# A change to a kernel

A Trainium2 kernel in Tile for eight cores. Each change is traced through the code before it is run; then its result is given, and at the end why.

## The inputs

From the reference program:

~~~python
kernel_name = 'mk_adj_ffn_d2_adj_r2_ffb9df'
~~~

The reference program's inputs, by name, type and shape, before any split over the cores:

~~~text
x: bfloat16 [2048, 128]
adj: bfloat16 [2048, 2048]
L0_gnn_W: bfloat16 [128, 128]
L0_gnn_bias: bfloat16 [128]
L0_gnn_b: bfloat16 [1]
L0_ffn_gate_w: bfloat16 [128, 16]
L0_ffn_gate_b: bfloat16 [16]
L0_ffn_w1: bfloat16 [16, 128, 256]
L0_ffn_w2: bfloat16 [16, 128, 256]
L0_ffn_w3: bfloat16 [16, 256, 128]
L1_gnn_W1: bfloat16 [64, 128]
L1_gnn_W2: bfloat16 [64, 64]
L1_gnn_W3: bfloat16 [64, 128]
L1_gnn_U1: bfloat16 [2, 128, 128]
L1_gnn_U2: bfloat16 [2, 128, 128]
L1_gnn_ln_g: bfloat16 [128]
L1_gnn_ln_b: bfloat16 [128]
L1_ffn_Wr: bfloat16 [128, 8]
L1_ffn_br: bfloat16 [8]
L1_ffn_W1: bfloat16 [8, 128, 256]
L1_ffn_b1: bfloat16 [8, 256]
L1_ffn_W2: bfloat16 [8, 256, 128]
L1_ffn_b2: bfloat16 [8, 128]
L1_ffn_gamma: bfloat16 [128]
L1_ffn_beta: bfloat16 [128]
~~~

## The kernel

This version passes the check below. Parts that the changes do not touch are left out, as marked.

~~~python
import math
from contextlib import ExitStack
import concourse.bass as bass
from concourse import mybir
from concourse.masks import make_identity
F = mybir.ActivationFunctionType
A = mybir.AluOpType
AX = mybir.AxisListType
BF = mybir.dt.bfloat16
F32 = mybir.dt.float32
PSUM = bass.MemoryType.PSUM
GROUPS = [list(range(8))]
NB = 16
ROWS = ("core_a", "core_b", "hbm")
EPS = 1e-5
N_BISECT = 8
RANGE = 2304.0
def input_shard_spec():
    return {"adj": (ROWS, None)}
def kernel(tc, ins, outs):
    nc = tc.nc
    out = outs[0]
    ins = {k: h[tuple(slice(None) for _ in h.shape)] for k, h in ins.items()}
    v, s, g, pe, sy = nc.vector, nc.scalar, nc.gpsimd, nc.tensor, nc.sync
    es = ExitStack()
    with es:
        const = es.enter_context(tc.tile_pool(name="const", bufs=1))
        act = es.enter_context(tc.tile_pool(name="act", bufs=1))
        wk = es.enter_context(tc.tile_pool(name="wk", bufs=2))
        sm = es.enter_context(tc.tile_pool(name="sm", bufs=3))
        s0es = ExitStack()
        es.enter_context(s0es)
        s0 = s0es.enter_context(tc.tile_pool(name="s0", bufs=1))
        pid = sy.partition_id()
        x_all = s0.tile([128, 8, 2, 128], BF, name="x_all")
# ... lines 36 to 38 left out
        x_own = act.tile([128, 2, 128], BF, name="x_own")
# ... lines 40 to 43 left out
        adj = s0.tile([128, 2, 2048], BF, name="adj")
        sy.dma_start(out=adj[:], in_=ins["adj"].rearrange("(p a) j -> p a j", a=2))
        def load(name, shape, ap, eng=sy):
            t = const.tile(shape, BF, name=name)
            eng.dma_start(out=t[:], in_=ap)
            return t
        b0 = load("b0", [128, 1], ins["L0_gnn_b"].partition_broadcast(128))
        W0 = load("W0", [128, 128], ins["L0_gnn_W"])
        bias0 = load("bias0", [128, 128], ins["L0_gnn_bias"].partition_broadcast(128))
        gw = load("gw", [128, 16], ins["L0_ffn_gate_w"])
        gb = load("gb", [1, 16], ins["L0_ffn_gate_b"].unsqueeze(0))
        w1 = load("w1", [128, 16, 256], ins["L0_ffn_w1"].rearrange("e d h -> d e h"))
        w2 = load("w2", [128, 16, 256], ins["L0_ffn_w2"].rearrange("e d h -> d e h"))
# ... lines 57 to 64 left out
        Wr = load("Wr", [128, 8], ins["L1_ffn_Wr"])
        br = load("br", [1, 8], ins["L1_ffn_br"].unsqueeze(0))
        F1 = load("F1", [128, 8, 256], ins["L1_ffn_W1"].rearrange("e d f -> d e f"))
        F2 = load("F2", [128, 8, 2, 128], ins["L1_ffn_W2"].rearrange("e (p q) o -> p e q o", q=2))
# ... lines 69 to 71 left out
        f1r = s0.tile([128, 8, 256], BF, name="f1r")
        sy.dma_start(out=f1r[:], in_=ins["L1_ffn_W1"][:, 0, :].partition_broadcast(128))
        g.tensor_tensor(F1[:], F1[:], f1r[:], A.subtract)
        sy.dma_start(out=F1[0:1], in_=ins["L1_ffn_b1"].unsqueeze(0))
        ident = const.tile([128, 128], BF, name="ident")
        make_identity(nc, ident[:])
        identf = const.tile([128, 128], F32, name="identf")
        v.tensor_copy(identf[:], ident[:])
        ones_row = const.tile([1, 256], BF, name="ones_row")
        v.memset(ones_row[:], 1.0)
        mhalf = const.tile([128, 2], F32, name="mhalf")
        v.memset(mhalf[:], -0.5)
        Ghi = const.tile([128, 128], BF, name="Ghi")
        Glo = const.tile([128, 128], BF, name="Glo")
        WT = const.tile([128, 5, 128], BF, name="WT")
        adjT = act.tile([128, NB, 2, 128], BF, name="adjT")
        x1 = act.tile([128, 2, 128], F32, name="x1")
        x2 = act.tile([128, 2, 128], F32, name="x2")
        x3 = act.tile([128, 2, 128], F32, name="x3")
        def ln_stats(src, n, tag):
            st = sm.tile([128, n, 6], F32, name="st_" + tag)
            mv = sm.tile([128, n, 2], F32, name="mv_" + tag)
            for k in range(n):
                v.bn_stats(st[:, k, :], src[:, k, :])
                v.bn_aggr(mv[:, k, :], st[:, k, :])
            return mv
        def layernorm2(src, dst_fn, tag):
            mv = ln_stats(src, 2, tag)
            ve = sm.tile([128, 2], F32, name="ve_" + tag)
            v.tensor_scalar(ve[:], mv[:, :, 1], EPS, None, A.add)
            rs = sm.tile([128, 2], F32, name="rs_" + tag)
            g.tensor_tensor(rs[:], ve[:], mhalf[:], A.pow)
            for a in range(2):
                v.tensor_scalar(dst_fn(a), src[:, a, :], mv[:, a, 0:1], rs[:, a : a + 1], A.subtract, A.mult)
        with ExitStack() as ph:
            p_tr = ph.enter_context(tc.tile_pool(name="p_tr", bufs=2, space=PSUM))
            p_s = ph.enter_context(tc.tile_pool(name="p_s", bufs=2, space=PSUM))
            p_acc = ph.enter_context(tc.tile_pool(name="p_acc", bufs=1, space=PSUM))
            wk0 = ph.enter_context(tc.tile_pool(name="wk0", bufs=2))
# ... lines 111 to 113 left out
            sdo = sm.tile([128, 2], F32, name="sdo")
            s.activation(sdo[:], mvo[:, :, 1], F.Sqrt, scale=128.0)
            ve = s0.tile([128, NB], F32, name="ve_all")
            v.tensor_scalar(ve[:], mv[:, :, 1], EPS, None, A.add)
            sd = sm.tile([128, 2, NB], F32, name="sd")
            s.activation(sd[:, 1, :], mv[:, :, 1], F.Sqrt, scale=128.0)
            s.activation(sd[:, 0, :], ve[:], F.Sqrt)
            rro = sm.tile([128, 2], F32, name="rro")
            v.reciprocal(rro[:], sdo[:])
            xno = wk.tile([128, 2, 128], BF, name="xno")
            for a in range(2):
                v.tensor_scalar(xno[:, a, :], x_own[:, a, :], mvo[:, a, 0:1], rro[:, a : a + 1], A.subtract, A.mult)
            rr = sm.tile([128, 2, NB], F32, name="rr")
            v.reciprocal(rr[:, 1], sd[:, 1])
            x0W = s0.tile([128, NB, 132], BF, name="x0W")
            g.memset(x0W[:, :, 128:132], 1.0)
            xn = s0.tile([128, NB, 128], BF, name="xn")
# ... lines 131 to 133 left out
            cr = sm.tile([128, NB], F32, name="cr")
            v.tensor_tensor(cr[:], rr[:, 0], sd[:, 1], A.mult)
            b8 = const.tile([128, 1], F32, name="b8")
            v.tensor_scalar(b8[:], b0[:], 0.125, None, A.mult)
            xb1 = wk.tile([128, 2, 128], F32, name="xb1")
            g.tensor_tensor(xb1[:], x_own[:], bias0[:].unsqueeze(1).to_broadcast([128, 2, 128]), A.add)
            adjr = adj[:].rearrange("q c (r p a) -> q c r a p", r=8, a=2)
            for k4 in range(4):
                pt = p_tr.tile([128, 4, 2, 128], BF, name="pt")
# ... lines 143 to 147 left out
            ptw = p_tr.tile([128, 8, 128], BF, name="pt")
# ... lines 149 to 151 left out
            xnT = s0.tile([128, NB, 128], BF, name="xnT")
            xnoT = wk.tile([128, 2, 128], BF, name="xnoT")
            pt = p_tr.tile([128, 4, 2, 128], BF, name="pt")
# ... lines 155 to 157 left out
            o_ps = [p_acc.tile([128, 132], F32, name=f"o_ps{a}") for a in range(2)]
            xno_flat = xnoT[:].rearrange("p a q -> p (a q)")
            for k4 in range(4):
                pt = p_tr.tile([128, 4, 128], BF, name="pt")
# ... lines 162 to 164 left out
                sp = p_s.tile([128, 4, 256], F32, name="sp")
                for kk in range(4):
                    pe.matmul(sp[:, kk, :], lhsT=xnT[:, k4 * 4 + kk, :], rhs=xno_flat, start=True, stop=True)
                th = wk0.tile([128, 4, 256], F32, name="th")
                s.activation(th[:], sp[:], F.Tanh, scale=b8[:, 0:1])
                ex = wk0.tile([128, 4, 256], BF, name="ex")
                s.activation(ex[:], th[:], F.Exp, scale=8.0)
                pw = p_tr.tile([128, 4, 128], F32, name="pt")
# ... lines 173 to 177 left out
                am = wk0.tile([128, 4, 2, 128], BF, name="am")
# ... lines 179 to 191 left out
            for a in range(2):
                rz = sm.tile([128, 1], F32, name="rz")
                v.reciprocal(rz[:], o_ps[a][:, 128:129])
                v.scalar_tensor_tensor(x1[:, a, :], o_ps[a][:, 0:128], rz[:, 0:1], xb1[:, a, :], A.mult, A.add)
            ptw = p_tr.tile([128, 8, 128], BF, name="pt")
# ... lines 197 to 199 left out
            tps = p_tr.tile([64, 128], F32, name="pt")
            pe.matmul(tps[:], lhsT=A2[:], rhs=A3[:], start=True, stop=True)
            Thi = wk.tile([64, 128], BF, name="Thi")
            Tlo = wk.tile([64, 128], BF, name="Tlo")
            v.tensor_copy(Thi[:], tps[:])
            v.tensor_tensor(Tlo[:], tps[:], Thi[:], A.subtract)
            gps = p_tr.tile([128, 128], F32, name="pt")
# ... lines 207 to 211 left out
        with ExitStack() as ph:
            p_h = ph.enter_context(tc.tile_pool(name="p_h", bufs=2, space=PSUM))
            p_m = ph.enter_context(tc.tile_pool(name="p_m", bufs=2, space=PSUM))
            p_o = ph.enter_context(tc.tile_pool(name="p_o", bufs=1, space=PSUM))
            wk1 = ph.enter_context(tc.tile_pool(name="wk1", bufs=3))
            lg = p_m.tile([128, 2, 16], F32, name="m")
# ... lines 218 to 221 left out
            xl = wk.tile([128, 2, 128], BF, name="xl")
            layernorm2(x1, lambda a: xl[:, a, :], "f0")
            pt = p_m.tile([128, 2, 128], BF, name="m")
            for a in range(2):
                pe.transpose(pt[:, a, :], xl[:, a, :], ident[:])
            xlT = act.tile([128, 256], BF, name="xlT")
            v.tensor_copy(xlT[:], pt[:].rearrange("p a q -> p (a q)"))
            m8 = sm.tile([128, 2, 8], F32, name="gm8")
# ... lines 230 to 233 left out
            gd = sm.tile([128, 2], F32, name="gd")
            v.tensor_tensor(gd[:], m8[:, :, 0], m8[:, :, 1], A.subtract)
            gt = sm.tile([128, 2], F32, name="gt")
            s.activation(gt[:], gd[:], F.Tanh, scale=0.5)
            g2 = sm.tile([128, 2], F32, name="g2")
            v.tensor_scalar(g2[:], gt[:], -0.5, 0.5, A.mult, A.add)
            DA = sm.tile([128, 2, 16], F32, name="DA")
            DB = sm.tile([128, 2, 16], F32, name="DB")
            D = wk.tile([128, 2, 16], BF, name="D")
            for a in range(2):
                v.tensor_scalar(DB[:, a, :], lg[:, a, :], m8[:, a, 0:1], gt[:, a : a + 1], A.is_ge, A.mult)
            for a in range(2):
                v.tensor_scalar(DA[:, a, :], lg[:, a, :], m8[:, a, 1:2], g2[:, a : a + 1], A.is_ge, A.mult)
            v.tensor_tensor(D[:], DA[:], DB[:], A.add)
            po = p_o.tile([128, 2, 128], F32, name="po")
            def expert_out(e, hd):
                for a in range(2):
                    for q in range(2):
                        pe.matmul(
                            po[:, a, :], lhsT=hd[:, q, a * 128 : a * 128 + 128], rhs=w3[:, e, q, :],
                            start=(e == 0 and q == 0 and a == 0), stop=(e == 15 and q == 1 and a == 1),
                        )
            pend = []
            for e2 in range(8):
                dps = p_m.tile([128, 2, 256], F32, name="m")
                for ee in range(2):
                    e = 2 * e2 + ee
                    for a in range(2):
                        pe.matmul(
                            dps[:, ee, a * 128 : a * 128 + 128],
                            lhsT=D[:, a, e : e + 1].to_broadcast([128, 128]), rhs=ident[:], start=True, stop=True,
                        )
                Db = wk1.tile([128, 2, 256], BF, name="Db")
                s.copy(Db[:], dps[:])
                xs = wk1.tile([128, 2, 256], BF, name="xs")
                v.tensor_tensor(xs[:], Db[:], xlT[:].unsqueeze(1).to_broadcast([128, 2, 256]), A.mult)
                for ee in range(2):
                    e = 2 * e2 + ee
                    h1 = p_h.tile([128, 2, 256], F32, name="h1")
                    h2 = p_h.tile([128, 2, 256], F32, name="h2")
                    for q in range(2):
                        pe.matmul(h1[:, q, :], lhsT=w1[:, e, q::2], rhs=xlT[:], start=True, stop=True)
                    for q in range(2):
                        pe.matmul(h2[:, q, :], lhsT=w2[:, e, q::2], rhs=xs[:, ee, :], start=True, stop=True)
                    sl = wk1.tile([128, 2, 256], BF, name="sl")
                    s.activation(sl[:], h1[:], F.Silu)
                    hd = wk1.tile([128, 2, 256], BF, name="hd")
                    v.tensor_tensor(hd[:], h2[:], sl[:], A.mult)
                    pend.append((e, hd))
                    if len(pend) > 1:
                        expert_out(*pend.pop(0))
            expert_out(*pend.pop(0))
            junk = sm.tile([128, 1], F32, name="junk0")
            s.activation(junk[:], sl[:, 0, 0:1], F.Exp)
            for a in range(2):
                v.tensor_tensor(x2[:, a, :], po[:, a, :], x1[:, a, :], A.add)
        with ExitStack() as ph:
            p_f = ph.enter_context(tc.tile_pool(name="p_f", bufs=2, space=PSUM))
            s2 = ph.enter_context(tc.tile_pool(name="s2", bufs=1))
            def send(cc, n, dst, src):
                inc = cc.remote_dma_broadcast_einops(dst, src, remote_sem=cc.sems[n], repeat="R p c -> S p R c")
                cc.wait_inc(cc.sems[n], inc, acquire=[dst])
            def transpose_own(src, dst, copy):
                pt = p_f.tile([128, 2, 128], BF, name="pf")
                for a in range(2):
                    pe.transpose(pt[:, a, :], src[:, a, 0:128], ident[:])
                copy(dst[:], pt[:].rearrange("p a q -> p (a q)"))
            zero8 = const.tile([128, 8], F32, name="zero8")
            v.memset(zero8[:], 0.0)
            Xo = [act.tile([128, 264], BF, name=f"Xo{k}") for k in range(2)]
            Xfo = [act.tile([128, 264], BF, name=f"Xfo{k}") for k in range(2)]
            XoT = [act.tile([128, 256], BF, name=f"XoT{k}") for k in range(2)]
            XfT = [act.tile([128, 256], BF, name=f"XfT{k}") for k in range(2)]
            Xg0 = s2.tile([128, 8, 264], BF, name="Xg0")
            Xfg = s2.tile([128, 8, 264], BF, name="Xfg")
            XTg = [s2.tile([128, 2, 8, 128], BF, name=f"XTg{k}") for k in range(2)]
            XU = s2.tile([128, NB, 132], BF, name="XU")
            hh0 = s2.tile([128, 2, 128], F32, name="hh0")
            hh = s2.tile([128, 2, 128], F32, name="hh")
            def r3(t):
                return t[:].rearrange("p (a c) -> p a c", a=2)
            for t in Xo[:1] + Xfo[:1]:
                g.memset(r3(t)[:, :, 128:132], 1.0)
            g.memset(XU[:, :, 128:132], 1.0)
            layernorm2(x2, lambda a: r3(Xo[0])[:, a, 0:128], "g")
            PTs = [s2.tile([128, 256], BF, name=f"PT{k}") for k in range(2)]
            def flip(step, a):
                pt = p_f.tile([128, 128], BF, name="pf")
                pe.transpose(pt[:], r3(Xo[step])[:, a, 0:128], ident[:])
                v.tensor_copy(XoT[step][:, a * 128 : a * 128 + 128], pt[:])
            def project(step, a):
                c = slice(a * 128, a * 128 + 128)
                pp = p_f.tile([128, 128], F32, name="pf")
                pe.matmul(pp[:], lhsT=Ghi[:], rhs=XoT[step][:, c], start=True, stop=False)
                pe.matmul(pp[:], lhsT=Glo[:], rhs=XoT[step][:, c], start=False, stop=True)
                v.tensor_copy(PTs[step][:, c], pp[:])
            rdeg = act.tile([128, 2], F32, name="rdeg")
            def propagate_f(step, src_g, src_own):
                sg = src_g[:].rearrange("p r (a c) -> p (r a) c", a=2)
                so = r3(src_own)
                pf = {}
                def piece(a, k4):
                    def run():
                        if k4 == 0:
                            pf[a] = p_f.tile([128, 132], F32, name="pf")
                            pe.matmul(pf[a][:, 0:129], lhsT=ident[:], rhs=so[:, a, 0:129], start=True, stop=False)
                        for k in range(4 * k4, 4 * k4 + 4):
                            pe.matmul(pf[a][:, 0:129], lhsT=adjT[:, k, a, :], rhs=sg[:, k, 0:129], start=False, stop=(k == NB - 1))
                        if k4 == 3:
                            if step == 0:
                                v.reciprocal(rdeg[:, a : a + 1], pf[a][:, 128:129])
                            s.activation(r3(Xfo[step])[:, a, 0:128], pf[a][:, 0:128], F.Copy, scale=rdeg[:, a : a + 1])
                    return run
                return [piece(a, k4) for a in range(2) for k4 in range(4)] + [
                    lambda: transpose_own(r3(Xfo[step]), XfT[step], s.copy)
                ]
            def attention(step, xg, finale, early, pe_fill):
                xt = XTg[step][:].rearrange("d a r c -> d (a r c)")
                PT = PTs[step]
                ET = s2.tile([128, 2, NB, 128], BF, name="ET")
                Es = [s2.tile([128, 2048], BF, name=f"E{a}") for a in range(2)]
                Z, T, t8, t, e8s = ([None, None] for _ in range(5))
                fill = []
                with tc.tile_pool(name=f"p_S{step}", bufs=3, space=PSUM, reuse_waits="tile") as p_S:
                    for a in range(2):
                        m24 = sm.tile([128, 24], F32, name=f"m24{a}")
                        parts = []
                        for h in range(2):
                            c0 = h * 1024
                            if a == 0 or h == 0:
                                parts.append((p_S.tile([128, 1024], F32, name="S"), c0, 1024))
                            else:
                                parts += [(p_f.tile([128, 512], F32, name="pf"), c0 + 512 * q, 512) for q in range(2)]
                        for n, (sp, c0, w) in enumerate(parts):
                            for q in range(0, w, 512):
                                pe.matmul(sp[:, q : q + 512], lhsT=PT[:, a * 128 : a * 128 + 128], rhs=xt[:, c0 + q : c0 + q + 512], start=True, stop=True)
                            v.max(m24[:, n * 8 : n * 8 + 8], sp[:])
                        m8 = sm.tile([128, 8], F32, name=f"m8{a}")
                        v.max(m8[:], m24[:, 0 : 8 * len(parts)])
                        nm = sm.tile([128, 1], F32, name=f"nm{a}")
                        v.tensor_scalar(nm[:], m8[:, 0:1], -1.0, None, A.mult)
                        zz = sm.tile([128, 3], F32, name=f"zz{a}")
                        e8s[a] = sm.tile([128, 8], BF, name=f"e8{a}")
                        for n, (sp, c0, w) in enumerate(parts):
                            s.activation(Es[a][:, c0 : c0 + w], sp[:], F.Exp, bias=nm[:, 0:1], accum_out=zz[:, n : n + 1])
                        s.activation(e8s[a][:], m8[:], F.Exp, bias=nm[:, 0:1])
                        Z[a] = sm.tile([128, 1], F32, name=f"Z{a}")
                        v.tensor_reduce(Z[a][:], zz[:, 0 : len(parts)], AX.X, A.add)
                        t[a] = sm.tile([128, 1], F32, name=f"t{a}")
                        v.tensor_scalar(t[a][:], Z[a][:], 0.1 / 2048 * math.sqrt(RANGE), None, A.mult)
                        T[a] = sm.tile([128, 1], F32, name=f"T{a}")
                        v.tensor_scalar(T[a][:], Z[a][:], 0.9, None, A.mult)
                        t8[a] = sm.tile([128, 1], F32, name=f"t8{a}")
                        fill += eight_boundary(a, e8s[a], T[a], t8[a])
                    early(e8s[1])
                    for a in range(2):
                        for h in range(2):
                            pt = p_S.tile([128, 8, 128], BF, name="S")
                            for kk in range(8):
                                k = h * 8 + kk
                                pe.transpose(pt[:, kk, :], Es[a][:, k * 128 : k * 128 + 128], ident[:])
                            if a == 0 or h == 0:
                                v.tensor_copy(ET[:, a, h * 8 : h * 8 + 8, :], pt[:])
                            else:
                                s.copy(ET[:, a, h * 8 : h * 8 + 8, :], pt[:])
                with tc.tile_pool(name=f"p_B{step}", bufs=2, space=PSUM, reuse_waits="tile") as p_B:
                    def spread(tb):
                        pb = p_B.tile([128, 8, 128], BF, name="tb")
                        pe.transpose(pb[:, 0, :], tb[:, 0:1].to_broadcast([128, 128]), ident[:])
                        return pb
                    Tb, dgs, Ms, acc, mts, dns = {}, {}, {}, {}, {}, {}
                    def begin(a):
                        tb = sm.tile([128, 1], BF, name=f"tb{a}")
                        v.tensor_copy(tb[:], t[a][:])
                        Tb[a] = spread(tb)
                    def probe(a, b0, b1):
                        if b0 == 0:
                            Ms[a] = wk.tile([128, NB, 128], BF, name=f"M{a}")
                            dgs[a] = p_B.tile([128, 128], F32, name="m")
                        v.tensor_tensor(
                            Ms[a][:, b0:b1, :], ET[:, a, b0:b1, :],
                            Tb[a][:, 0, :].unsqueeze(1).to_broadcast([128, b1 - b0, 128]), A.is_gt,
                        )
                        for b in range(b0, b1):
                            pe.matmul(dgs[a][:], lhsT=Ms[a][:, b, :], rhs=ET[:, a, b, :], start=(b == 0), stop=(b == NB - 1))
                    def finish(a, k):
                        r = RANGE ** (0.5 ** (k + 2))
                        last = k + 1 == N_BISECT
                        Fk = sm.tile([128, 1], F32, name=f"Fk{a}")
                        up = sm.tile([128, 1], F32, name=f"up{a}")
                        told = t[a]
                        def mass():
                            dummy = wk.tile([128, 128], BF, name="dummy")
                            v.scalar_tensor_tensor(dummy[:], dgs[a][:], 1.0, ident[:], A.mult, A.mult, accum_out=Fk[:])
                            if last:
                                c = RANGE ** -(0.5 ** (N_BISECT + 1)) * (1.0 - 2.0**-8)
                                v.tensor_scalar(told[:], told[:], c, None, A.mult)
                        def decide():
                            v.tensor_scalar(up[:], Fk[:], T[a][:, 0:1], r - 1.0 / r, A.is_ge, A.mult)
                        def move():
                            if not last:
                                tb = sm.tile([128, 1], BF, name=f"tb{a}")
                                v.scalar_tensor_tensor(tb[:], up[:], 1.0 / r, told[:], A.add, A.mult)
                                Tb[a] = spread(tb)
                            t[a] = sm.tile([128, 1], F32, name=f"t{a}")
                            v.scalar_tensor_tensor(t[a][:], up[:], 1.0 / r, told[:], A.add, A.mult)
                        return [mass, decide, move]
                    def mask(a):
                        th = sm.tile([128, 1], F32, name=f"th{a}")
                        Mi = wk.tile([128, 2048], BF, name=f"M{a}")
                        mts[a] = []
                        def half(h):
                            c = slice(h * 1024, h * 1024 + 1024)
                            v.tensor_scalar(Mi[:, c], Es[a][:, c], th[:, 0:1], None, A.is_gt)
                            mt = p_B.tile([128, 8, 128], BF, name="mt" if a == 0 else "tb")
                            for kk in range(8):
                                k = h * 8 + kk
                                pe.transpose(mt[:, kk, :], Mi[:, k * 128 : k * 128 + 128], ident[:])
                            mts[a].append(mt)
# ... lines 453 to 457 left out
                    def apply(a, b0, b1):
                        if b0 == 0:
                            acc[a] = p_B.tile([128, 132], F32, name="m")
                        AT = wk.tile([128, 8, 128], BF, name="AT")
                        h = b0 // 8
                        n = b1 - b0
                        v.tensor_tensor(AT[:, 0:n], mts[a][h][:, b0 - 8 * h : b1 - 8 * h], ET[:, a, b0:b1, :], A.mult)
                        for k in range(b0, b1):
                            pe.matmul(acc[a][:, 0:129], lhsT=AT[:, k - b0, :], rhs=xg(k), start=(k == 0), stop=(k == NB - 1))
                    def close(a):
                        dn = sm.tile([128, 1], F32, name=f"dn{a}")
                        return [
                            lambda: v.scalar_tensor_tensor(dn[:], Z[a][:], 1e-12, acc[a][:, 128:129], A.mult, A.max),
                            lambda: v.reciprocal(dn[:], dn[:]),
                        ] + finale(a, acc[a], dn)
                    def run(*lists):
                        for n in range(max(map(len, lists))):
                            for one in lists:
                                if n < len(one):
                                    one[n]()
                    L = N_BISECT - 1
# ... lines 479 to 481 left out
                    with tc.manual_schedule(engines={mybir.EngineType.PE, mybir.EngineType.DVE}):
                        begin(0)
                        for n, (a, k) in enumerate(seq):
# ... lines 485 to 487 left out
                            if prev and prev[0] == a:
                                run(finish(*prev), fill[:2])
                                del fill[:2]
                                prev = None
                            if prev:
                                two = fill[:2]
                                del fill[:2]
                                c = 10 if two else 9
                                probe(a, 0, c)
                                run(finish(*prev), two or [lambda: probe(a, 9, 11)])
                                probe(a, 10 if two else 11, 16)
                            else:
                                probe(a, 0, 8)
                                probe(a, 8, 16)
                            for one in pe_fill.get(n, ()):
                                one()
                        m0 = mask(0)
                        m0[0]()
# ... lines 506 to 510 left out
                        f1[2]()
                        apply(0, 0, 8)
                        probe(1, 0, 8)
                        apply(0, 8, 16)
                        probe(1, 8, 16)
                        f1, c0 = finish(1, L) + mask(1), close(0)
                        run(f1[:3], c0[:3])
                        f1[3]()
                        f1[4]()
                        run(c0[3:], f1[5:])
                        apply(1, 0, 8)
                        apply(1, 8, 12)
                        apply(1, 12, 16)
                        run(close(1))
                assert not fill
            def eight_boundary(a, e8, T, t8):
                ef = sm.tile([128, 8], F32, name=f"ef{a}")
                cs = sm.tile([128, 8], F32, name=f"cs{a}")
                pre = sm.tile([128, 8], F32, name=f"pre{a}")
                done = sm.tile([128, 1], F32, name=f"done{a}")
                return [
                    lambda: v.tensor_copy(ef[:], e8[:]),
                    lambda: v.tensor_tensor_scan(cs[:], ef[:], zero8[:], 0.0, A.add, A.add),
                    lambda: v.tensor_tensor(pre[:], cs[:], ef[:], A.subtract),
                    lambda: v.tensor_scalar(done[:], cs[:, 7:8], T[:, 0:1], 1.0 - 2.0**-8, A.is_ge, A.mult),
                    lambda: v.tensor_scalar(pre[:], pre[:], T[:, 0:1], 4.0, A.is_ge, A.mult),
                    lambda: v.tensor_tensor(pre[:], pre[:], ef[:], A.add),
                    lambda: v.tensor_reduce(t8[:], pre[:], AX.X, A.min),
                    lambda: v.tensor_tensor(t8[:], t8[:], done[:], A.mult),
                ]
            for a in range(2):
                flip(0, a)
            with tc.collective(
                replica_groups=GROUPS, shared_outs=[XTg[0][:, 0], XTg[0][:, 1], Xg0[:]], sems=3
            ) as cc:
                send(cc, 0, XTg[0][:, 0], XoT[0][:, 0:128])
                send(cc, 1, XTg[0][:, 1], XoT[0][:, 128:256])
                send(cc, 2, Xg0[:], Xo[0][:])
            for a in range(2):
                project(0, a)
            def send_f():
                with tc.collective(replica_groups=GROUPS, shared_outs=[Xfg[:]], sems=1) as cc:
                    send(cc, 0, Xfg[:], Xfo[0][:])
                ccx.append(next_es.enter_context(tc.collective(
                    replica_groups=GROUPS, shared_outs=[XTg[1][:, 0], XTg[1][:, 1]], sems=2
                )))
            ccx = []
            next_es = ExitStack()
            def store_next(a, acc, dn):
                def put():
                    v.tensor_scalar(r3(Xo[1])[:, a, 0:128], acc[:, 0:128], dn[:, 0:1], None, A.mult)
                def turn():
                    flip(1, a)
                    send(ccx[0], a, XTg[1][:, a], XoT[1][:, a * 128 : a * 128 + 128])
                return [put, turn, lambda: project(1, a)]
            pe_fill = {n + 1: [piece] for n, piece in enumerate(propagate_f(0, Xg0, Xo[0]))}
            pe_fill[9].append(send_f)
            with next_es:
                attention(0, lambda k: Xg0[:, k % 8, (k // 8) * 132 : (k // 8) * 132 + 129], store_next, lambda _: None, pe_fill)
            hx = hh[:]
            def store_h(a, acc, dn):
                return [
                    lambda: v.scalar_tensor_tensor(hx[:, a, :], acc[:, 0:128], dn[:, 0:1], hh0[:, a, :], A.mult, A.add)
                ]
            def xu_group(q):
                def run():
                    px = p_f.tile([128, 4, 128], F32, name="pf")
                    for kk in range(4):
                        k = 4 * q + kk
                        pe.matmul(px[:, kk, :], lhsT=XTg[1][:, k // 8, k % 8, :], rhs=WT[:, 4, :], start=True, stop=True)
                    s.copy(XU[:, 4 * q : 4 * q + 4, 0:128], px[:])
                return run
            def early_terms(a):
                def run():
                    pz = p_f.tile([128, 128], F32, name="pf")
                    terms = [(XfT[0], 1), (XoT[1], 3), (XfT[1], 2)]
                    for n, (t, w) in enumerate(terms):
                        pe.matmul(pz[:], lhsT=t[:, a * 128 : a * 128 + 128], rhs=WT[:, w, :], start=(n == 0), stop=(n == 2))
                    v.tensor_tensor(hh0[:, a, :], pz[:], r3(Xo[0])[:, a, 0:128], A.add)
                return run
            pe_fill = {n + 1: [piece] for n, piece in enumerate(propagate_f(1, Xfg, Xfo[0]))}
            for q in range(4):
                pe_fill[10 + q] = [xu_group(q)]
            pe_fill[12].append(early_terms(0))
            pe_fill[13].append(early_terms(1))
            def early1(last_exp):
                junk = sm.tile([128, 8], F32, name="junk")
                s.activation(junk[:], last_exp[:], F.Gelu)
            attention(1, lambda k: XU[:, k, 0:129], store_h, early1, pe_fill)
            x2b = wk.tile([128, 2, 128], F32, name="x2b")
            g.tensor_tensor(x2b[:], x2[:], lnb[:].unsqueeze(1).to_broadcast([128, 2, 128]), A.add)
            def affine_norm(src, gain, rest, dst_fn, tag):
                for a in range(2):
                    st = sm.tile([128, 6], F32, name=f"st{a}")
                    mv = sm.tile([128, 2], F32, name=f"mv{a}")
                    v.bn_stats(st[:], src[:, a, :])
                    v.bn_aggr(mv[:], st[:])
                    rs = sm.tile([128, 1], F32, name=f"rs{a}")
                    v.tensor_scalar(rs[:], mv[:, 1:2], EPS, None, A.add)
                    g.tensor_tensor(rs[:], rs[:], mhalf[:, 0:1], A.pow)
                    cg = wk.tile([128, 128], F32, name="cg")
                    v.scalar_tensor_tensor(cg[:], src[:, a, :], mv[:, 0:1], gain, A.subtract, A.mult)
                    v.scalar_tensor_tensor(dst_fn(a), cg[:], rs[:, 0:1], rest[:, a, :], A.mult, A.add)
            affine_norm(hh, lng[:], x2b, lambda a: x3[:, a, :], "h")
        with ExitStack() as ph:
            p_h = ph.enter_context(tc.tile_pool(name="p_h3", bufs=4, space=PSUM))
            p_m = ph.enter_context(tc.tile_pool(name="p_m3", bufs=2, space=PSUM))
            p_y = ph.enter_context(tc.tile_pool(name="p_y", bufs=1, space=PSUM))
            s3 = ph.enter_context(tc.tile_pool(name="s3", bufs=1))
            Wrf = const.tile([128, 8], F32, name="Wrf")
            v.tensor_scalar(Wrf[:], Wr[:], 1.0 / 2048, None, A.mult)
            brf = const.tile([1, 8], F32, name="brf")
            v.tensor_copy(brf[:], br[:])
            ones_f = const.tile([1, 128], F32, name="ones_f")
            v.memset(ones_f[:], 1.0)
            tie = const.tile([128, 8], F32, name="tie")
            for e in range(8):
                g.memset(tie[:, e : e + 1], -3e-8 * e)
            xr = s3.tile([128, 2, 128], F32, name="xr")
            X4 = s3.tile([128, 2, 128], BF, name="X4")
            g.memset(X4[:, :, 0:1], 1.0)
            pm = p_m.tile([128, 1], F32, name="m")
            for a in range(2):
                st = sm.tile([128, 6], F32, name=f"st{a}")
                mv = sm.tile([128, 2], F32, name=f"mv{a}")
                v.bn_stats(st[:], x3[:, a, :])
                v.bn_aggr(mv[:], st[:])
                rs = sm.tile([128, 1], F32, name=f"rs{a}")
                v.tensor_scalar(rs[:], mv[:, 1:2], EPS, None, A.add)
                g.tensor_tensor(rs[:], rs[:], mhalf[:, 0:1], A.pow)
                nmu = sm.tile([128, 1], F32, name=f"nmu{a}")
# ... lines 642 to 646 left out
            cm = s3.tile([128, 1], F32, name="cm")
            v.tensor_copy(cm[:], pm[:])
            cmg = s3.tile([128, 8, 1], F32, name="cmg")
            with tc.collective(replica_groups=GROUPS, shared_outs=[cmg[:]], sems=1) as cc:
                (recv,) = cc.sems
                inc = cc.remote_dma_broadcast_einops(cmg[:], cm[:], remote_sem=recv, repeat="R p c -> S p R c")
                cc.wait_inc(recv, inc, acquire=[cmg[:]])
            pt = p_m.tile([128, 2, 128], BF, name="m")
            for a in range(2):
                pe.transpose(pt[:, a, :], X4[:, a, :], ident[:])
            X4T = s3.tile([128, 256], BF, name="X4T")
            v.tensor_copy(X4T[:], pt[:].rearrange("p a q -> p (a q)"))
            x3b = s3.tile([128, 2, 128], F32, name="x3b")
            g.tensor_tensor(x3b[:], x3[:], bet[:].unsqueeze(1).to_broadcast([128, 2, 128]), A.add)
            def exp_of(u, scale, tag):
                th = sm.tile([128, 8], F32, name="th" + tag)
                s.activation(th[:], u, F.Tanh, scale=scale)
                den = sm.tile([128, 8], F32, name="den" + tag)
                v.tensor_scalar(den[:], th[:], -1.0, 1.0, A.mult, A.add)
                v.reciprocal(den[:], den[:])
                ex = sm.tile([128, 8], F32, name="ex" + tag)
                su = sm.tile([128, 1], F32, name="su" + tag)
                v.scalar_tensor_tensor(ex[:], th[:], 1.0, den[:], A.add, A.mult, accum_out=su[:])
                v.reciprocal(su[:], su[:])
                return ex, su
            hg = s3.tile([128, 8, 2, 256], BF, name="hg")
            def hidden(e):
                h1 = p_h.tile([128, 2, 256], F32, name="h")
                for q in range(2):
                    pe.matmul(h1[:, q, :], lhsT=F1[:, e, q::2], rhs=X4T[:], start=True, stop=True)
                s.activation(hg[:, e, :, :], h1[:], F.Gelu)
            cmean = sm.tile([128, 1], F32, name="cmean")
            u = sm.tile([128, 8], F32, name="u")
            rw = sm.tile([128, 8], F32, name="rw")
            key = sm.tile([128, 8], F32, name="key")
            k8 = sm.tile([128, 8], F32, name="k8")
            mx = sm.tile([128, 8], F32, name="mx")
            CAP = 320.0 / 2048
            with tc.manual_schedule(engines={mybir.EngineType.PE, mybir.EngineType.Activation}):
                pl = p_m.tile([128, 8], F32, name="m")
# ... lines 687 to 697 left out
                top = sm.tile([128, 1], F32, name="top")
                v.tensor_scalar(top[:], su[:], CAP, None, A.min)
                u2 = sm.tile([128, 8], F32, name="u2")
# ... lines 701 to 706 left out
                u3 = sm.tile([128, 8], F32, name="u3")
# ... lines 708 to 710 left out
                for n in range(6):
                    warm = p_h.tile([128, 512], F32, name="h")
                    pe.matmul(warm[:], lhsT=ident[:], rhs=hg[:, 6, :, :].rearrange("p q t -> p (q t)"), start=True, stop=True)
                ex, _ = exp_of(u3[:], 0.5, "3")
            w8 = s3.tile([128, 8], F32, name="w8")
            sw = s3.tile([128, 1], F32, name="sw")
            v.scalar_tensor_tensor(w8[:], key[:], k8[:, 1:2], ex[:], A.is_ge, A.mult, accum_out=sw[:])
            F2s = s3.tile([128, 8, 2, 128], BF, name="F2s")
# ... lines 719 to 724 left out
            pw = p_m.tile([8, 128], F32, name="m")
            pe.transpose(pw[:], w8[:], identf[:])
            w8T = sm.tile([8, 128], BF, name="w8T")
            v.tensor_copy(w8T[:], pw[:])
            yo = s3.tile([128, 2, 128], F32, name="yo")
            pys = [p_y.tile([128, 128], F32, name=f"py{a}") for a in range(2)]
# ... lines 731 to 737 left out
            fin = s3.tile([128, 256], BF, name="fin")
            affine_norm(yo, gam[:], x3b, lambda a: fin[:, a * 128 : a * 128 + 128], "y")
            fing = s3.tile([128, 8, 256], BF, name="fing")
            with tc.collective(replica_groups=GROUPS, shared_outs=[fing[:]], sems=1) as cc:
                (recv,) = cc.sems
                inc = cc.remote_dma_broadcast_einops(fing[:], fin[:], remote_sem=recv, repeat="R p c -> S p R c")
                cc.wait_inc(recv, inc, acquire=[fing[:]])
            sy.dma_start(
                out=out[:, :].rearrange("(r p a) d -> p r (a d)", r=8, a=2), in_=fing[:]
            )
~~~

## The check

Each version is built for the chip and then run in the instruction-level simulator with its race detector on. The run must end, and the outputs must be finite and agree with the reference within bounds. A version can fail by a data race, a semaphore race, a deadlock, NaN or inf, wrong values, a read of memory that it has not written, or a refusal by the build. The simulator fills memory that was never written with NaN and refuses most reads of bytes that still belong to an earlier tile. Tile gives a tile its slot at its first write; tiles of one tag take their slots in the order in which the code first writes them, while other ready work may be reordered; a deadlock over slots is found when the kernel is built. The race detector takes semaphore waits and drains, with what follows from them, as order. Queue order serves between TensorE's matmuls and transposes, except in the row-tile case below; on another engine it does not order a compute instruction's write after an earlier compute instruction's read, whatever the distance. It also counts as data races, when nothing orders them, two engines on one PSUM bank and 32-partition quadrant, reads included; two matmuls from different row tiles of one tiling mode into one bank and quadrant; and two Pool instructions in which different Q7 cores both read or both write the same 16 partitions, the cores being counted from each operand's start partition. A wait on an engine's compute instruction covers its earlier compute instructions. Most reads of SBUF or PSUM bytes last written under another tensor's name are refused, padding included.

## Change 1, to the kernel above

~~~diff
--- before.py
+++ after.py
@@ -15,6 +15,8 @@
 EPS = 1e-5
 N_BISECT = 8
 RANGE = 2304.0
+N_FINE = 10
+RANGE_FINE = 20800.0
 def input_shard_spec():
     return {"adj": (ROWS, None)}
 def kernel(tc, ins, outs):
@@ -298,6 +300,8 @@
                 for a in range(2):
                     pe.transpose(pt[:, a, :], src[:, a, 0:128], ident[:])
                 copy(dst[:], pt[:].rearrange("p a q -> p (a q)"))
+            ones_col = const.tile([128, 1], BF, name="ones_col")
+            v.memset(ones_col[:], 1.0)
             zero8 = const.tile([128, 8], F32, name="zero8")
             v.memset(zero8[:], 0.0)
             Xo = [act.tile([128, 264], BF, name=f"Xo{k}") for k in range(2)]
@@ -347,6 +351,151 @@
                 return [piece(a, k4) for a in range(2) for k4 in range(4)] + [
                     lambda: transpose_own(r3(Xfo[step]), XfT[step], s.copy)
                 ]
+            def attention_sharp(step, xg, finale, side_work, last_work):
+                xt = XTg[step][:].rearrange("d a r c -> d (a r c)")
+                PT = PTs[step]
+                ET = s2.tile([128, 2, NB, 128], BF, name="ET")
+                Es = [s2.tile([128, 2048], BF, name=f"E{a}") for a in range(2)]
+                Z, T, ce, nm, zz, t, tfb, cands, parts = ([None, None] for _ in range(9))
+                flag = sm.tile([1, 1], mybir.dt.int32, name="flag")
+                dve = {mybir.EngineType.DVE}
+                def run(*lists):
+                    for n in range(max(map(len, lists))):
+                        for one in lists:
+                            if n < len(one):
+                                one[n]()
+                def mass(vals, thr, out_):
+                    w = math.prod(vals.shape[1:])
+                    dummy = wk.tile([128, w], BF, name="M0" if w > 128 else "dummy")
+                    v.scalar_tensor_tensor(dummy[:], vals, thr, vals, A.is_gt, A.mult, accum_out=out_)
+                def bisect(a, vals, k, out_=None):
+                    n_steps = N_FINE
+                    r = RANGE_FINE ** (0.5 ** (k + 2))
+                    c = RANGE_FINE ** -(0.5 ** (n_steps + 1)) * (1.0 - 2.0**-8) if k + 1 == n_steps else 1.0
+                    Fk = sm.tile([128, 1], F32, name=f"Fk{a}")
+                    up = sm.tile([128, 1], F32, name=f"up{a}")
+                    def first():
+                        if k == 0:
+                            t[a] = sm.tile([128, 1], F32, name=f"t{a}")
+                            v.tensor_scalar(t[a][:], Z[a][:], 0.1 / 2048 * math.sqrt(RANGE_FINE) * (1.0 - 2.0**-9), None, A.mult)
+                        mass(vals, t[a][:, 0:1], Fk[:])
+                    def move():
+                        told = t[a]
+                        t[a] = sm.tile([128, 1], F32, name=f"t{a}") if out_ is None else out_
+                        v.scalar_tensor_tensor(t[a][:], up[:], c / r, told[:], A.add, A.mult)
+                    return [
+                        first,
+                        lambda: v.tensor_scalar(up[:], Fk[:], T[a][:, 0:1], c * (r - 1.0 / r), A.is_ge, A.mult),
+                        move,
+                    ]
+                def check(a, fb):
+                    v8 = sm.tile([128, 1], F32, name=f"v8{a}")
+                    F8 = sm.tile([128, 1], F32, name=f"F8{a}")
+                    bad = sm.tile([128, 1], BF, name=f"bad{a}")
+                    def count():
+                        v.tensor_tensor(bad[:], F8[:], T[a][:], A.is_lt)
+                        pe.matmul(fb[:], lhsT=bad[:], rhs=ones_col[:], start=(a == 0), stop=(a == 1))
+                    return [
+                        lambda: v.tensor_reduce(v8[:], ce[a][:, :, 7], AX.X, A.max),
+                        lambda: mass(cands[a], v8[:, 0:1], F8[:]),
+                        count,
+                    ]
+                lead = 4
+                with tc.tile_pool(name=f"p_S{step}", bufs=3, space=PSUM, reuse_waits="tile") as p_S:
+                    with tc.manual_schedule(engines={mybir.EngineType.DVE, mybir.EngineType.Activation}):
+                        for a in range(2):
+                            c32 = sm.tile([128, NB, 8], F32, name=f"c32{a}")
+                            tfb[a] = sm.tile([128, 1], F32, name=f"tfb{a}")
+                            parts[a] = []
+                            for h in range(2):
+                                c0 = h * 1024
+                                if a == 0 or h == 0:
+                                    parts[a].append((p_S.tile([128, 1024], F32, name="S"), c0, 1024))
+                                else:
+                                    parts[a] += [(p_f.tile([128, 512], F32, name="pf"), c0 + 512 * q, 512) for q in range(2)]
+                            for sp, c0, w in parts[a]:
+                                for q in range(0, w, 512):
+                                    pe.matmul(sp[:, q : q + 512], lhsT=PT[:, a * 128 : a * 128 + 128], rhs=xt[:, c0 + q : c0 + q + 512], start=True, stop=True)
+                                for q in range(0, w, 128):
+                                    v.max(c32[:, (c0 + q) // 128, :], sp[:, q : q + 128])
+                            nm[a] = sm.tile([128, 1], F32, name=f"nm{a}")
+                            v.tensor_reduce(nm[a][:], c32[:, :, 0], AX.X, A.max)
+                            v.memset(tfb[a][:], 0.0)
+                            v.tensor_scalar(nm[a][:], nm[a][:], -1.0, None, A.mult)
+                            ce[a] = sm.tile([128, NB, 8], BF, name=f"ce{a}")
+                            cands[a] = ce[a][:].rearrange("p k e -> p (k e)")
+                            zz[a] = sm.tile([128, 3], F32, name=f"zz{a}")
+                            s.activation(ce[a][:], c32[:], F.Exp, bias=nm[a][:, 0:1])
+                            for n, (sp, c0, w) in enumerate(parts[a]):
+                                s.activation(Es[a][:, c0 : c0 + w], sp[:], F.Exp, bias=nm[a][:, 0:1], accum_out=zz[a][:, n : n + 1])
+                            Z[a] = sm.tile([128, 1], F32, name=f"Z{a}")
+                            T[a] = sm.tile([128, 1], F32, name=f"T{a}")
+                        def totals(a):
+                            return [
+                                lambda: v.tensor_reduce(Z[a][:], zz[a][:, 0 : len(parts[a])], AX.X, A.add),
+                                lambda: v.tensor_scalar(T[a][:], Z[a][:], 0.9, None, A.mult),
+                            ]
+                        fb = p_S.tile([1, 1], F32, name="S")
+                        run(totals(0))
+                        run(bisect(0, cands[0], 0), check(0, fb))
+                        for k in range(1, lead):
+                            run(bisect(0, cands[0], k))
+                        run(totals(1))
+                        run(check(1, fb), bisect(0, cands[0], lead))
+                        v.tensor_copy(flag[:], fb[:])
+                        for a in range(2):
+                            for h in range(2):
+                                pt = p_S.tile([128, 8, 128], BF, name="S")
+                                for kk in range(8):
+                                    k = h * 8 + kk
+                                    pe.transpose(pt[:, kk, :], Es[a][:, k * 128 : k * 128 + 128], ident[:])
+                                s.copy(ET[:, a, h * 8 : h * 8 + 8, :], pt[:])
+                    side_work()
+                rv = nc.values_load(flag[0:1, 0:1], engines=[mybir.EngineType.DVE], min_val=0, max_val=256)
+                with tc.If(rv > 0):
+                    keep = t[0]
+                    for a in range(2):
+                        for k in range(N_FINE):
+                            run(bisect(a, Es[a][:], k, tfb[a] if k + 1 == N_FINE else None))
+                    t[0], t[1] = keep, None
+                last_work()
+                with tc.tile_pool(name=f"p_B{step}", bufs=2, space=PSUM, reuse_waits="tile") as p_B:
+                    Tb, acc = {}, {}
+                    def threshold(a):
+                        tb = sm.tile([128, 1], BF, name=f"tb{a}")
+                        def spread():
+                            Tb[a] = p_B.tile([128, 8, 128], BF, name="tb")
+                            pe.transpose(Tb[a][:, 0, :], tb[:, 0:1].to_broadcast([128, 128]), ident[:])
+                        return [lambda: v.tensor_tensor(tb[:], t[a][:], tfb[a][:], A.max), spread]
+                    def apply(a, b0, b1):
+                        n = b1 - b0
+                        M = wk.tile([128, 8, 128], BF, name="Mt")
+                        AT = wk.tile([128, 8, 128], BF, name="AT")
+                        def cut():
+                            if b0 == 0:
+                                acc[a] = p_B.tile([128, 132], F32, name="m")
+                            v.tensor_tensor(M[:, 0:n], ET[:, a, b0:b1], Tb[a][:, 0, :].unsqueeze(1).to_broadcast([128, n, 128]), A.is_gt)
+                        def take():
+                            v.tensor_tensor(AT[:, 0:n], M[:, 0:n], ET[:, a, b0:b1], A.mult)
+                            for k in range(b0, b1):
+                                pe.matmul(acc[a][:, 0:129], lhsT=AT[:, k - b0, :], rhs=xg(k), start=(k == 0), stop=(k == NB - 1))
+                        return [cut, take]
+                    def close(a):
+                        dn = sm.tile([128, 1], F32, name=f"dn{a}")
+                        return [
+                            lambda: v.scalar_tensor_tensor(dn[:], Z[a][:], 1e-12, acc[a][:, 128:129], A.mult, A.max),
+                            lambda: v.reciprocal(dn[:], dn[:]),
+                        ] + finale(a, acc[a], dn)
+                    with tc.manual_schedule(engines={mybir.EngineType.PE, mybir.EngineType.DVE}):
+                        for k in range(lead + 1, N_FINE):
+                            run(bisect(0, cands[0], k), bisect(1, cands[1], k - lead - 1))
+                        rest = [one for k in range(N_FINE - lead - 1, N_FINE) for one in bisect(1, cands[1], k)]
+                        run(rest, threshold(0) + [lambda: None] + apply(0, 0, 4) + apply(0, 4, 8) + apply(0, 8, 12) + apply(0, 12, 16))
+                        run(threshold(1), close(0)[:2])
+                        run(apply(1, 0, 8), close(0)[2:])
+                        run(apply(1, 8, 12))
+                        run(apply(1, 12, 16))
+                        run(close(1))
             def attention(step, xg, finale, early, pe_fill):
                 xt = XTg[step][:].rearrange("d a r c -> d (a r c)")
                 PT = PTs[step]
@@ -548,12 +697,6 @@
                 send(cc, 2, Xg0[:], Xo[0][:])
             for a in range(2):
                 project(0, a)
-            def send_f():
-                with tc.collective(replica_groups=GROUPS, shared_outs=[Xfg[:]], sems=1) as cc:
-                    send(cc, 0, Xfg[:], Xfo[0][:])
-                ccx.append(next_es.enter_context(tc.collective(
-                    replica_groups=GROUPS, shared_outs=[XTg[1][:, 0], XTg[1][:, 1]], sems=2
-                )))
             ccx = []
             next_es = ExitStack()
             def store_next(a, acc, dn):
@@ -563,10 +706,19 @@
                     flip(1, a)
                     send(ccx[0], a, XTg[1][:, a], XoT[1][:, a * 128 : a * 128 + 128])
                 return [put, turn, lambda: project(1, a)]
-            pe_fill = {n + 1: [piece] for n, piece in enumerate(propagate_f(0, Xg0, Xo[0]))}
-            pe_fill[9].append(send_f)
+            def side_work():
+                for piece in propagate_f(0, Xg0, Xo[0]):
+                    piece()
+                with tc.collective(replica_groups=GROUPS, shared_outs=[Xfg[:]], sems=1) as cc:
+                    send(cc, 0, Xfg[:], Xfo[0][:])
+            def open_next():
+                ccx.append(next_es.enter_context(tc.collective(
+                    replica_groups=GROUPS, shared_outs=[XTg[1][:, 0], XTg[1][:, 1]], sems=2
+                )))
             with next_es:
-                attention(0, lambda k: Xg0[:, k % 8, (k // 8) * 132 : (k // 8) * 132 + 129], store_next, lambda _: None, pe_fill)
+                attention_sharp(
+                    0, lambda k: Xg0[:, k % 8, (k // 8) * 132 : (k // 8) * 132 + 129], store_next, side_work, open_next
+                )
             hx = hh[:]
             def store_h(a, acc, dn):
                 return [
~~~

### Trace

1. The hunks, in the diff's order.
   - Constants `N_FINE = 10` and `RANGE_FINE = 20800.0` are added.
   - `ones_col`, a [128,1] bf16 const tile, gets a memset.
   - `attention_sharp` is new. It reuses s2 tags `ET`, `E0`, `E1` and sm tags `t`, `Fk`, `up`, `zz`, `nm`, `Z`, `T`, `tb`, `dn`. It adds sm tags `c32`, `ce`, `tfb`, `v8`, `F8`, `bad`, `flag` and the wk tag `Mt`. It uses wk tags `M0`, `dummy`, `AT`, and PSUM tags `S`, `pf`, `tb`, `m`. It has a runtime `tc.If`.
   - `send_f` is removed. `side_work` and `open_next` hold its two collectives.
   - The step 0 call goes to `attention_sharp`. Step 1 keeps `attention`.

2. Arithmetic of the bisection. At k=0, r = 20800^(1/4) and `up` is 0 or c(r − 1/r), so (up + c/r)·told is told·r·c or told·c/r. The last step, k=9, multiplies c = 20800^-(1/2048)·(1 − 2^-8). That is the lower end of the last interval with a margin. The range runs from 0.1Z/2048 to about 1.016Z, so the eight-boundary patch is not needed for the top. Does rounding to bf16 in `threshold` lose an element? For v = 1.0078125, t is at most 1.003876, below the midpoint 1.00390625, so it rounds to 1.0 and v stays above it.

3. Candidates. `v.max(c32[:, (c0 + q) // 128, :], sp[:, q : q + 128])` covers indices 0..7 for h=0 and 8..15 for h=1, and the two `pf` parts at 1024 and 1536 give 8..11 and 12..15. All 16 rows are written before `tensor_reduce` reads `c32[:, :, 0]`. Elements above v8 are all candidates, so a row with F8 ≥ T is decided as the full row would be.

4. PSUM space: `S` is 4 KiB, two banks, times three, so six; `pf` takes two more. That makes eight. `p_B` opens after `p_S` closes and has `tb` and `m`, four banks. It fits.

5. Slots of `S`. The tiles are two for a=0, one for a=1, then `fb`, then four `pt`. `fb` is first written by `pe.matmul(fb[:], lhsT=bad[:], ...)`, needing the first `S` tile free. Its readers are the DVE maxes and `s.activation(Es[0]...)`, all earlier in the manual orders. `fb` is freed by `v.tensor_copy(flag[:], fb[:])`, and the ACT copies of `pt` do not feed it. No cycle.

6. `fb` accumulates with start at a=0 and stop at a=1. Other groups run between them, but two live tiles do not share a bank, so the `first_mm` clearing described in the Trainium skill's PSUM page touches only their own banks. `ones_col` is written by its memset before. The flag value is an integer count up to 256, written before `values_load`.

7. The `If` block. `keep = t[0]` is read again after it, while `t0` tiles rotate inside: one at k=0, then one per move for k=0..8, ten in all, over three slots. Could this block? Slots come from a free pool: `keep` holds one, told and the new tile hold the other two, and each told is freed by its move. Nothing needs `keep`'s slot. `tfb` is memset earlier, so both branches leave it written. After the block `t[1] = None`, and `bisect(1, cands[1], 0)` makes a new tile at k=0.

8. Order of the bisections. Before the block, a=0 has k=0, 1..3, and 4. After it k=5..9 is paired with a=1 k=0..4, then `rest` has a=1 k=5..9: fifteen entries. The second list has 2 + 1 + 8 = 11 entries, so it fits beside them. `threshold(0)` reads t[0] after k=9, and `Tb[0]` is written by `spread` before the first `cut`.

9. `apply` operands: `cut` has one PSUM input, `Tb`, and one SBUF input; `take` has two SBUF inputs at partition 0. For b0=4, `AT[:, 0:4]` is written and `AT[:, k - b0]` read for k=4..7. `Mt` and `AT` each rotate over two slots, freed by the `take` or by matmuls already queued. acc[0] starts at k=0 and stops at k=15. Closed.

10. `close`. The code is `dn = sm.tile([128, 1], F32, name=f"dn{a}")` followed by a list of two writers and `finale(a, acc[a], dn)`. Each call makes its own tile. In `attention` the passing code calls it once: `f1, c0 = finish(1, L) + mask(1), close(0)`, then slices `c0[:3]` and `c0[3:]`. How does the new code call it? It has `run(threshold(1), close(0)[:2])` and later `run(apply(1, 0, 8), close(0)[2:])`. These are two calls.

11. Following those calls by hand. First call: tile dnA; items 0 and 1 are kept, the `scalar_tensor_tensor` with max that writes dnA and the reciprocal in place. Its `finale` items are dropped, so dnA is never read afterwards. Second call: tile dnB; items 0 and 1, dnB's only writers, are dropped. Items 2.. are `put`, `turn` and `project`, and `put` is closed over dnB. `put` runs `v.tensor_scalar(r3(Xo[1])[:, a, 0:128], acc[:, 0:128], dn[:, 0:1], None, A.mult)` with dnB as the scalar. Nothing writes dnB anywhere. Sharing the tag `dn0` does not help: the tag has three sm slots, and dnB is a separate tile that gets a slot only at a first write, which does not occur.

12. Does a=1 share this? `run(close(1))` calls once and runs all its items, so its dn is written first. Only a=0 is hit, on every core and whether or not the `If` is taken.

13. The collectives: `side_work` opens and closes the `Xfg` one before the `If`, and `open_next` fills `ccx` before `turn` uses `ccx[0]`. The body of the `If` has DVE work only, so cores that take different branches still issue the same sends. No suspicion stays there. Space growth is about 10 KiB (`c32` 3, `ce` 1.5, `Mt` 4, small tags about 1), which is small.

14. Weighing. The one certain fault is the read of dnB in `put`, which no branch or schedule avoids; the rest is closed by the lines quoted. The forecast is that the version fails on a read of a tile that was never written, either when the tile without a slot is read or when its bytes are refused. A NaN in `Xo[1]` would be the later symptom if the read went through.

Verdict before the run: it reads memory that it has not written, or goes out of bounds (chance of passing: 4 in 100).

### Result

The version deadlocked.

~~~text
concourse.bass_interp.DeadlockException: Deadlock detected!
Tile t0_1156 (needed by I-1153, BassTileConditionalBlock from kernel.py::455) is waiting for a slot of tag 't0' (without tag= or offset=, a tile's tag is its name) of pool 'sm' (bufs=3); only 1 of that tag's slots is held (by t0_1050), but this control-flow block can't start until as many are free as its body uses.
If the tiles on a line above must be live at the same time, raise bufs= for their tag or give some of them another tag.
Core 0, ins I-1308, InstTensorScalarPtr from kernel.py::370 deadlocked waiting for instruction I-1222, InstTensorScalarPtr from kernel.py::370 to start in instruction I-1308
Core 0, ins I-1310, InstTensorScalarPtr from kernel.py::380 deadlocked waiting for instruction I-1308, InstTensorScalarPtr from kernel.py::370 to start in instruction I-1310
Core 0, ins I-1310, InstTensorScalarPtr from kernel.py::380 deadlocked waiting for instruction I-1289, InstTensorScalarPtr from kernel.py::385 to start in instruction I-1310
Core 0, ins I-1312, InstTensorScalarPtr from kernel.py::370 deadlocked waiting for instruction I-1310, InstTensorScalarPtr from kernel.py::380 to complete in instruction I-1312
Core 0, ins I-1312, InstTensorScalarPtr from kernel.py::370 deadlocked waiting for instruction I-1293, InstTensorScalarPtr from kernel.py::370 to start in instruction I-1312
Core 0, ins I-1313, InstTensorScalarPtr from kernel.py::388 deadlocked waiting for instruction I-1308, InstTensorScalarPtr from kernel.py::370 to complete in instruction I-1313
Core 0, ins I-1313, InstTensorScalarPtr from kernel.py::388 deadlocked waiting for instruction I-1223, InstTensorScalarPtr from kernel.py::388 to start in instruction I-1313
Core 0, ins I-1313, InstTensorScalarPtr from kernel.py::388 deadlocked waiting for instruction I-1312, InstTensorScalarPtr from kernel.py::370 to start in instruction I-1313
Core 0, ins I-1314, InstTens
~~~

## Trying a fix

The message says that the `If` block, I-1153, cannot start: it needs all the `t0` slots its body uses, and `t0_1050` holds one of three. That tile is `keep = t[0]`, made by the candidate bisection and read after the block. For a=0 the body makes ten `t0` tiles, one at k=0 and one per move for k=0..8, so it likely cycles through all three slots. Two being free, as step 7 counted, is not enough, since the block is one unit. `bisect` sharing the name `t{a}` set it off. The full-row search gets its own tag; more bufs for the pool would enlarge every `sm` tag. The I-1308 to I-1314 lines, cut at the end, are behind this. The unwritten dn of step 11 is mended too: `close(0)` must be called once.

~~~diff
--- before.py
+++ after.py
@@ -371,4 +371,5 @@
                 def bisect(a, vals, k, out_=None):
                     n_steps = N_FINE
+                    tname = f"t{a}" if math.prod(vals.shape[1:]) <= 128 else f"tfull{a}"
                     r = RANGE_FINE ** (0.5 ** (k + 2))
                     c = RANGE_FINE ** -(0.5 ** (n_steps + 1)) * (1.0 - 2.0**-8) if k + 1 == n_steps else 1.0
@@ -377,10 +378,10 @@
                     def first():
                         if k == 0:
-                            t[a] = sm.tile([128, 1], F32, name=f"t{a}")
+                            t[a] = sm.tile([128, 1], F32, name=tname)
                             v.tensor_scalar(t[a][:], Z[a][:], 0.1 / 2048 * math.sqrt(RANGE_FINE) * (1.0 - 2.0**-9), None, A.mult)
                         mass(vals, t[a][:, 0:1], Fk[:])
                     def move():
                         told = t[a]
-                        t[a] = sm.tile([128, 1], F32, name=f"t{a}") if out_ is None else out_
+                        t[a] = sm.tile([128, 1], F32, name=tname) if out_ is None else out_
                         v.scalar_tensor_tensor(t[a][:], up[:], c / r, told[:], A.add, A.mult)
                     return [
@@ -492,6 +493,7 @@
                         rest = [one for k in range(N_FINE - lead - 1, N_FINE) for one in bisect(1, cands[1], k)]
                         run(rest, threshold(0) + [lambda: None] + apply(0, 0, 4) + apply(0, 4, 8) + apply(0, 8, 12) + apply(0, 12, 16))
-                        run(threshold(1), close(0)[:2])
-                        run(apply(1, 0, 8), close(0)[2:])
+                        c0 = close(0)
+                        run(threshold(1), c0[:2])
+                        run(apply(1, 0, 8), c0[2:])
                         run(apply(1, 8, 12))
                         run(apply(1, 12, 16))
~~~

The body then draws on `tfull0` and `tfull1`, which nothing holds at its start, and `keep` stays alive in `t0` outside the body's demand. Two tags of three one-word columns add very little space. One `close(0)` list lets the same dn be written, inverted and read by `put`. The remaining risk is a fault that the deadlock hid, in the branch, the two collectives or the result's accuracy. None is visible in the printed lines, so passing is likelier than not. Chance of passing: 75 in 100.

The patched version passed the check.

The run confirms that the build now orders the conditional block and that the check passes; the patched version was not run on a chip. The patch cures the fault for the check and adds no order. It gives up no part of the change, only the space of two more tags, `tfull0` and `tfull1`. The tag hunks and the `c0 = close(0)` hunk ran together, so neither is proven alone. No other printed place needs mending.

## Why change 1 failed

The deciding rule is the message's: a conditional block starts only when as many slots of a tag are free as its body uses. Behind it stands Tile's treatment of an If as one indivisible unit. The next reader of `keep` is `bisect(0, cands[0], 5)`, which is ordered behind the block, so the block and the release of `keep` wait for each other. In the version before the change, `finish` also carries `told` across new `t{a}` tiles, but no conditional block stands around it, so slots can be freed one at a time.

The second fault has its own rule: a tile made by a call belongs to that call's closures, so two calls give a writer and a reader of different tiles. Before the change, `f1, c0 = finish(1, L) + mask(1), close(0)` called once and sliced one list.

On a chip. The build stops while the instructions are being ordered, so no program exists and nothing reaches a chip.

The trace in hindsight. Step 7 reached the right place and closed it wrongly. It counted the tiles correctly, then said "Nothing needs `keep`'s slot". That assumes slots are handed out one by one inside the body. It did not ask what `with tc.If(rv > 0):` has to find free before it starts. The printed evidence was `bufs=3`, more than three `t0` tiles in the body, and `keep` restored to `t[0]` for readers after the block.

Step 14 called the `dn` read "the one certain fault" and the rest closed, which was false for the slots of step 7. The build stops earlier, so that forecast could not come true.

Steps 10 and 11 do describe a real defect in the code. Its effect was never run alone: the deadlock hid it, and the patched version mends it in the same try.

To carry over. When a change puts a rotating tag inside a `tc.If` body, compare the slots the body uses with those held by tiles of the same tag that are read after the block. A live tile that leaves too few free at the block's start, and whose last reader is ordered behind the block, deadlocks the build, even if one-by-one rotation would fit.
